# A change to a kernel

A Trainium2 kernel in raw Bass. Each change is traced through the code before it is run; then its result is given, and at the end why.

## The inputs

The reference program's inputs, by name, type and shape:

~~~text
L0_attn_x: float32 [1, 4096, 256]
L0_attn_ln_w: float32 [256]
L0_attn_ln_b: float32 [256]
L0_attn_W_in: float32 [256, 768]
L0_attn_conv_w: float32 [384, 3]
L0_attn_A: float32 [16, 16]
L0_attn_Bm: float32 [16, 384]
L0_attn_Cm: float32 [384, 16]
L0_attn_W_out: float32 [384, 256]
L0_ffn_sim_matrix: float32 [256, 16]
L0_ffn_gates: float32 [16]
L0_ffn_q_proj: float32 [16, 256, 128]
L0_ffn_k_proj: float32 [16, 256, 128]
L0_ffn_v_proj: float32 [16, 256, 128]
L0_ffn_o_proj: float32 [16, 128, 256]
L0_c: float32 [1, 256]
L0_wmod: float32 [256, 1536]
~~~

## The kernel

This version passes the check below. Parts that the changes do not touch are left out, as marked.

~~~python
from contextlib import ExitStack
import concourse.bass as bass
from concourse import mybir
F32 = mybir.dt.float32
F32R = mybir.dt.float32r
ALU = mybir.AluOpType
ACT = mybir.ActivationFunctionType
AX_X = mybir.AxisListType.X
def adaln_block_kernel(nc, x, ln_w, ln_b, w_in, conv_w, a_mat, a_mat_t, bm_t, cm_t, w_out,
                       sim, gates, q_proj, k_proj, v_proj, o_proj, cond, wmod, out):
    P = 128
    N, C = x.shape
# ... lines 13 to 15 left out
    S = a_mat.shape[0]
    TAPS = conv_w.shape[1]
    E, _, H = q_proj.shape
    BT = 512
    TT = BT // P
# ... lines 21 to 38 left out
    def upto(i, p, per, k=0):
        return i * (2 * per) + (p * per + k)
    def wait(eng, sem, value):
        if not isinstance(value, int) or value > 0:
            eng.wait_ge(sem, value)
    class Link:
# ... lines 45 to 49 left out
        def done(self, ins):
            ins.then_inc(self.sem, 1)
            self.n += 1
        def wait(self):
            self.eng.wait_ge(self.sem, self.base + self.n)
# ... lines 55 to 67 left out
    with ExitStack() as whole:
        def alloc(stack):
            def sb(name, shape, dt=F32):
                return stack.enter_context(nc.sbuf_tensor(name, shape, dt))
# ... lines 72 to 74 left out
        sb = alloc(whole)
# ... lines 76 to 82 left out
        ps = whole.enter_context(nc.psum_tensor("ps", [P, 8, 512], F32))
# ... lines 84 to 138 left out
        sb = alloc(one)
# ... lines 140 to 293 left out
        PAIRS = E // 2
# ... lines 295 to 315 left out
        with nc.Block() as block:
            @block.sync
            def _(sp):
# ... lines 319 to 390 left out
                def slot(i, p, ahead):
# ... lines 392 to 402 left out
                    if ahead == 0:
                        for g in range(NB - 1):
# ... lines 405 to 422 left out
                            for n in range(*OP_GROUPS[g // 2] if g % 2 else (0, 0)):
                                store_o(n)
                                if n + 3 < PAIRS:
# ... lines 426 to 430 left out
            def _(pool):
# ... lines 432 to 447 left out
                def inv_std(i, p, n):
                    pool.wait_ge(mv_ready, upto(i, p, 2, n + 1))
                    link_a.done(nc.gpsimd.tensor_tensor(var_eps[:, n], mv[:, n, :, 1], eps[:], ALU.add))
# ... lines 451 to 460 left out
                def second_norm(i, p):
                    link_b.block(i, p)
                    pool.wait_ge(mv2_ready, upto(i, p, 1, 1))
                    link_b.done(nc.gpsimd.tensor_tensor(var_eps[:, 2], mv[:, 2, :, 1], eps[:], ALU.add))
                    link_b.wait()
                    nc.gpsimd.tensor_tensor(rs[:, 2], var_eps[:, 2], minus_half[:], ALU.pow).then_inc(rs2_ready, 1)
                def residual(i, p):
# ... lines 468 to 473 left out
                    nc.gpsimd.tensor_tensor(x2, xt, hb, ALU.add).then_inc(r_ready, 1)
# ... lines 475 to 477 left out
                def row_norms(i, p):
# ... lines 479 to 481 left out
                    link_b.done(nc.gpsimd.tensor_scalar(sumsq[:], sumsq[:], 1e-24, None, ALU.max))
# ... lines 483 to 541 left out
            def _(act):
# ... lines 543 to 568 left out
                def data_out(i, p, first=False):
                    wait(act, conv_ready, upto(i, p, 1, 0))
                    wait(act, u_ready, upto(i, p, 1, 0))
                    if first:
                        act.wait_ge(mod_mm, 3)
                        nc.scalar.mul(data[:, :, 0:TAPS - 1], ident[:, 0:FI * (TAPS - 1)].rearrange(
# ... lines 575 to 582 left out
                def evacuate_projection(f0, f1, i, p):
                    for f in range(f0, f1):
                        act.wait_ge(proj_mm, upto(i, p, 2 * FI, f + 1))
                        src = ps[:, X0 + (f + 2) % 3, :]
                        if f < FI:
                            nc.scalar.copy(data[:, f, TAPS - 1:], src)
                            nc.scalar.mul(cv[:, f], src, cw[:, f, TAPS - 1:TAPS]).then_inc(proj_evac, 1)
# ... lines 590 to 661 left out
                data_out(0, 0, first=True)
# ... lines 663 to 717 left out
            def _(dve):
# ... lines 719 to 726 left out
                def stats(src, n, chain):
                    for t in range(TT):
                        ins = nc.vector.bn_stats(bst[:, n, t], src[:, t])
                    chain.done(ins)
# ... lines 731 to 739 left out
                def modulate(dst, src, n, first):
                    for t in range(TT):
                        ins = nc.vector.scalar_tensor_tensor(out=dst[:, t], in0=src[:, t], scalar=mv[:, n, t, 0:1],
                                                             in1=modv[:, first], op0=ALU.subtract, op1=ALU.mult)
                    return ins
                def shift(dst, n, second):
                    for t in range(TT):
                        ins = nc.vector.scalar_tensor_tensor(out=dst[:, t], in0=dst[:, t], scalar=rs[:, n, t:t + 1],
                                                             in1=modv[:, second], op0=ALU.mult, op1=ALU.add)
                    return ins
                def norm_piece(n, i, p):
# ... lines 751 to 754 left out
                    elif n == 1:
                        wait(dve, r_ready, upto(i, p, 1, 0))
                        dve.wait_ge(mv_ready, upto(i, p, 2, 1))
                        link.done(modulate(hb, xt, 0, 1))
                    elif n == 2:
                        link.wait()
                        dve.wait_ge(rs_ready, upto(i, p, 2, 1))
                        link.done(shift(hb, 0, 0))
# ... lines 763 to 769 left out
                def conv_piece(j, i, p):
# ... lines 771 to 775 left out
                    for f in range(FI):
                        ins = nc.vector.scalar_tensor_tensor(out=cv[:, f], in0=data[:, f, j:j + BT],
                                                             scalar=cw[:, f, j:j + 1], in1=cv[:, f],
                                                             op0=ALU.mult, op1=ALU.add)
                    if j < TAPS - 2:
                        taps.done(ins)
                    else:
                        ins.then_inc(conv_ready, 1)
                def carry_in(i, p):
                    dve.wait_ge(scan_in, upto(i, p, 16, 16))
                    dve.wait_ge(carry_mm, upto(i, p, 1, 0))
                    tt(scan_s[0][0:S, 0:1], scan_s[0][0:S, 0:1], ps[0:S, X2, 0:1], ALU.add
                       ).then_inc(carry_added, 1)
                def scan_step(k, i, p):
# ... lines 790 to 792 left out
                    tt(scan_s[(k + 1) % 2][:], scan_s[k % 2][:], ps[:, X0, (k % 2) * GT:(k % 2 + 1) * GT], ALU.add
# ... lines 794 to 805 left out
                def op(ins):
                    more.done(ins)
                out_ps = ps[:, X0:X0 + 2, :].rearrange("p b (t c) -> p (b t) c", c=C)
                def x2_piece(n, i, p):
                    if n == 0:
# ... lines 811 to 813 left out
                        tt(x2, x2, out_ps, ALU.add).then_inc(x2_ready, 1)
# ... lines 815 to 836 left out
                def route_piece(n, i, p):
# ... lines 838 to 864 left out
                    elif n == 4:
                        link.wait()
                        op(nc.vector.scalar_tensor_tensor(out=lg_rest[:], in0=first_hot[:], scalar=-1e30,
                                                          in1=lg[:], op0=ALU.mult, op1=ALU.add))
# ... lines 869 to 880 left out
                    elif n == 7:
                        link.wait()
                        op(tt(pick[:], pick[:], first_hot[:], ALU.add))
# ... lines 884 to 886 left out
                        op(tt(pick[:], pick[:], hard[:], ALU.add))
                    elif n == 8:
# ... lines 889 to 892 left out
                        op(tr(w_sum[:], pick[:], AX_X, ALU.add))
# ... lines 894 to 937 left out
                pre.done(tt(c_sig[:], c_sig[:], c_col[:], ALU.mult))
# ... lines 939 to 941 left out
                pre.done(ins)
                dve.wait_ge(mod_mm, 1)
                ts(modv[:, 1], ps[:, X0, C:2 * C], 1.0, None, ALU.add)
                pre.done(nc.vector.tensor_copy(modv[:, 0], ps[:, X0, 0:C]))
# ... lines 946 to 951 left out
                ts(modv[:, 4], ps[:, X2, 0:C], 1.0, None, ALU.add)
# ... lines 953 to 957 left out
                for blk in (powers[:, 0, pad:], powers_t[:, 0]):
                    ins = tt(blk, blk, ident[:], ALU.add)
# ... lines 960 to 964 left out
                pre.done(tt(sim_sq[:], simt, simt, ALU.mult))
# ... lines 966 to 969 left out
                pre.done(ins)
                pre.wait()
                for n, g in enumerate((2, 5)):
                    nc.vector.scalar_tensor_tensor(out=modv[:, g], in0=modv[:, g], scalar=-1.0,
                                                   in1=modv[:, g], op0=ALU.mult, op1=ALU.max)
                    ins = ts(g_tmp[:, n], g_tmp[:, n], -1.0, None, ALU.add)
                pre.done(ins)
# ... lines 977 to 1024 left out
                def slot(i, p, ahead):
                    c, a = following(i, p), (i + 1, p)
                    dve.wait_ge(w_ready, upto(i, p, 1, 1))
                    for s in range(STEPS):
# ... lines 1029 to 1035 left out
                        else:
                            dve.wait_ge(moe_acc, upto(i, p, STEPS, s))
                            nc.vector.scalar_tensor_tensor(out=dst, in0=src, scalar=w, in1=dst,
                                                           op0=ALU.mult, op1=ALU.add).then_inc(moe_acc, 1)
# ... lines 1040 to 1060 left out
            def _(pe):
# ... lines 1062 to 1101 left out
                def input_term(i, p, first=False):
                    pe.wait_ge(u_ready, upto(i, p, 1, 1))
                    pe.wait_ge(proj_evac, upto(i, p, 2 * FI, 2 * FI))
                    if not first:
# ... lines 1106 to 1116 left out
                def scan_piece(k, i, p, first=False):
# ... lines 1118 to 1120 left out
                    elif first:
# ... lines 1122 to 1188 left out
                pe.wait_ge(bu_ready, 1)
                n2_transposes(0, 1)
                pe.wait_ge(col_ss, 1)
                next_power(8)
                pe.wait_ge(pow_ready, SCAN)
                for k in range(SCAN):
                    scan_piece(k, 0, 0, first=True)
                for f in range(FI):
                    project(f, 0, 1, early=True)
                pe.wait_ge(parts_ready, 1)
                pe.wait_ge(wout_ready, 1)
                pe.wait_ge(proj_evac, 3 * FI)
                y_piece(0, 0, 2)
                out_piece(0, 0)
                for f in range(FI, 2 * FI):
                    project(f, 0, 1, early=True)
                input_term(0, 1, first=True)
                pe.wait_ge(bu_ready, 2)
                h2_transposes(0, 0)
                pe.wait_ge(sn_ready, 1)
                logits_piece(0, 0)
                pe.wait_ge(w_lo_ready, E)
                def slot(i, p, ahead):
                    c, a = following(i, p), (i + 1, p)
                    pe.wait_ge(xlo_ready, upto(i, p, 1, 1))
                    for s in range(STEPS):
                        t, e = divmod(s, E)
                        wait(pe, moe_acc, upto(i, p, STEPS, s - MOE_BANKS + 1))
                        rows = slice(t * P, (t + 1) * P)
                        for k in range(KC):
                            for n, (x_part, w_part) in enumerate(((xt_hi, w_hi), (xt_hi, w_lo), (xt_lo, w_hi))):
                                ins = nc.tensor.matmul(
                                    ps[:, s % MOE_BANKS, 0:H3], x_part[p][:, k, rows],
                                    w_part[:, k, e].rearrange("p t h -> p (t h)"),
                                    start=(k == 0 and n == 0), stop=(k == KC - 1 and n == 2))
                        ins.then_inc(moe_mm, 1)
                        if s == 4 and not (isinstance(i, int) and 2 * i + p == 0):
                            qk_transposes(*before(i, p), TT - 1)
                        if e == 4 and t:
                            qk_transposes(i, p, t - 1)
                        r = s - late(i, p)
                        if ahead:
                            if r == 0:
                                carry_piece(*c)
                            if r in SCAN_AT:
                                scan_piece(SCAN_AT[r], *c)
                            if r == PE_Y:
                                y_piece(*c, ahead)
                            if r == PE_OUT:
                                out_piece(*c)
                            if r == PE_TRANSPOSE_H2:
                                h2_transposes(*c)
                            if r == PE_LOGITS:
                                logits_piece(*c)
                        if ahead >= 2:
                            if r == PE_TRANSPOSE_N2:
                                n2_transposes(*a)
                            if PE_PROJECT <= r < PE_PROJECT + 2 * FI:
                                project(r - PE_PROJECT, *a)
                            if r == PE_BU:
                                input_term(*a)
                        if not ahead and s >= MAX_FROM and (s - MAX_FROM) % 2 == 0 and (s - MAX_FROM) // 2 < MAX_EARLY:
                            max_piece((s - MAX_FROM) // 2)
                    if ahead == 0:
                        qk_transposes(i, p, TT - 1)
                slots(pe, slot)
        one.close()
        three = whole.enter_context(ExitStack())
        sb = alloc(three)
        v_lo = sb("v_lo", [P, NT, H], F32R)
        o_hi = sb("o_hi", [P, E, C], F32R)
        o_lo = sb("o_lo", [P, E, C], F32R)
        PB = 3
        pf = sb("pf", [P, PB, BT])
        p_hi = sb("p_hi", [P, PB, BT], F32R)
        p_lo = sb("p_lo", [P, PB, BT], F32R)
        rest = memory_rest[:]
        p_sum = rest[:, 0:2 * BT].rearrange("p (q n) -> p q n", q=2)
        ot_hi = sb("ot_hi", [P, 2, BT], F32R)
        ot_lo = sb("ot_lo", [P, 2, BT], F32R)
# ... lines 1269 to 1278 stand in the diff
        neg_max_ready = sem("neg_max_ready")
        diag_ready = sem("diag_ready")
        shift_mm = sem("shift_mm")
        shift_ready = sem("shift_ready")
        seeded = sem("seeded")
        act_scaled = sem("act_scaled")
        act_summed = sem("act_summed")
        s_mm = sem("s_mm")
        pf_ready = sem("pf_ready")
        p_hi_ready = sem("p_hi_ready")
        p_lo_ready = sem("p_lo_ready")
        p_summed = sem("p_summed")
        pv_mm = sem("pv_mm")
        sum_mm = sem("sum_mm")
        inv_sum_ready = sem("inv_sum_ready")
        w_out_ready = sem("w_out_ready")
        ot_hi_ready = sem("ot_hi_ready")
        ot_lo_ready = sem("ot_lo_ready")
        o_mm = sem("o_mm")
        y_acc = sem("y_acc")
        yo_ready = sem("yo_ready")
        x2_in = [sem(f"x2_in{t}") for t in range(TT)]
        tail_scaled = sem("tail_scaled")
        tail_summed = sem("tail_summed")
        tail_acc = sem("tail_acc")
        out_done = [sem("out_done0"), sem("out_done1")]
        S_BANK, MAX_BANK, O_BANK, Y_BANK = 0, 2, 3, 5
        MAX_BANKS = (MAX_BANK, 7)
        SUM_BANK = Y_BANK
        MAX_AT, n = {}, 0
        for j in range(NT):
            MAX_AT[j] = [n + m for m in range(2 if j % 3 == 0 else 1) if n + m < NT] if j >= 4 else []
            n += len(MAX_AT[j])
        MAX_DONE = max(j for j in range(NT) if MAX_AT[j]) + 1
        LAG = 2
        assert TT * PAIRS == NT and TT * KG == NT
        TAIL_BANKS = (5, 6, 0, 1, 2, 7)
        act_part = p_sum[:, 0].rearrange("p (a c) -> p a c", a=2)
        class Split:
            def __init__(self, act_pairs):
                self.act_pairs = act_pairs
                self.act_per_tile = len(act_pairs)
                self.dve_first = min(n for n in range(PAIRS) if n not in act_pairs)
                self.adds = 2 * len(act_pairs) - 1
                self.act_per_block = TT * len(act_pairs)
                self.dve_per_block = 2 * (NT - self.act_per_block)
            def by_act(self, j):
                return j % PAIRS in self.act_pairs
            def n_act(self, j):
# ... lines 1328 to 1334 stand in the diff
            start()
            body(0, 0, True, False)
            body(0, 1, False, False)
            with eng.Fori(1, NB // 2 - 1) as i:
                body(i, 0, False, False)
                body(i, 1, False, False)
            body(NB // 2 - 1, 0, False, False)
            body(NB // 2 - 1, 1, False, True)
            finish()
        with nc.Block() as block:
            @block.sync
            def _(sp):
                for g in range(NB):
                    sp.wait_ge(v_out, 32 * (g + 1) * TT if g < NB - 1 else 32 * (NT - TT) + 16 * TT)
                    sp.dma_start(v_lo[:, g * TT:(g + 1) * TT, :].bitcast(F32),
                                 tok_view(v_dram[1])[:, g * TT:(g + 1) * TT, :]).then_inc(vlo_in[g], 16)
                for l, part in enumerate((o_hi, o_lo)):
                    for n in range(3):
                        sp.wait_ge(op_out[n], 32 * len(range(n, PAIRS, 3)))
                    sp.dma_start(part[:].bitcast(F32), o_dram[l]).then_inc(o_in, 16)
                ov = tok_view(out)
                x2v = tok_view(x2_dram)
                def load_x2(i, p, t):
                    sp.dma_start(x2b[:, t:t + 1], x2v[:, tiles(i, p, t), :]).then_inc(x2_in[t], 16)
                def outputs(i, p, last=False):
                    for t in range(TT):
                        sp.wait_ge(yo_ready, upto(i, p, TT, t + 1))
                        sp.dma_start(ov[:, tiles(i, p, t), :], yo[:, t % 2:t % 2 + 1, :]).then_inc(out_done[t % 2], 16)
                        if not last:
                            load_x2(*following(i, p), t)
                for t in range(TT):
                    load_x2(0, 0, t)
                outputs(0, 0)
                outputs(0, 1)
                with sp.Fori(1, NB // 2 - 1) as i:
                    outputs(i, 0)
                    outputs(i, 1)
                outputs(NB // 2 - 1, 0)
                outputs(NB // 2 - 1, 1, last=True)
                for n in range(2):
                    sp.wait_ge(out_done[n], 16 * NB * TT // 2)
            @block.gpsimd
# ... lines 1377 to 1399 stand in the diff
                        pool.wait_ge(pf_ready, upto(i, p, NT, j + 1))
                        if j == 0:
                            wait(pool, sum_mm, upto(i, p, 1, -1))
                            apart(pool)
                            nc.gpsimd.tensor_copy(p_sum[:, p], pf[:, 0]).then_inc(p_summed, 1)
                        else:
                            pool.wait_ge(p_summed, upto(i, p, NT, j))
                            nc.gpsimd.tensor_tensor(p_sum[:, p], p_sum[:, p], pf[:, j % PB], ALU.add
                                                    ).then_inc(p_summed, 1)
                        if not first:
                            if j >= LAG and MAIN.by_act(j - LAG):
                                add_halves(*before(i, p), j - LAG)
                            if j % PAIRS == LAG + 1 and j >= PAIRS:
                                finish_tile(*before(i, p), j // PAIRS - 1)
                    if not first:
                        for j in range(NT - LAG, NT):
                            if MAIN.by_act(j):
                                add_halves(*before(i, p), j)
                        finish_tile(*before(i, p), TT - 1)
                def finish():
                    done = 0
                    for j in range(NT):
                        if not TAIL.by_act(j):
                            continue
                        t, a = j // PAIRS, TAIL.n_act(j)
                        halves = [pf[:, a % PB, n * C:(n + 1) * C] for n in range(2)]
                        total = act_part[:, t % 2]
                        pool.wait_ge(tail_scaled, a + 1)
                        if j % PAIRS == TAIL.act_pairs[0]:
                            wait(pool, yo_ready, NT - TT + t - 1 if t >= 2 else 0)
                            nc.gpsimd.tensor_tensor(total, halves[0], halves[1], ALU.add).then_inc(tail_summed, 1)
                            done += 1
                        else:
                            for n in range(2):
                                pool.wait_ge(tail_summed, done)
                                nc.gpsimd.tensor_tensor(total, total, halves[n], ALU.add).then_inc(tail_summed, 1)
                                done += 1
                def start():
                    for n in range(3):
                        pool.wait_ge(op_out[n], 32 * len(range(n, PAIRS, 3)))
                cycle(pool, start, body, finish)
            @block.scalar
            def _(act):
                def load_q(i, p):
                    queries = bass.ds(i * (2 * BT) + p * BT, BT)
                    for l, q_part in enumerate((q_hi, q_lo)):
                        act.dma_start(q_part[:, p].bitcast(F32), qk_dram[l, :, 0, queries]).then_inc(q_in, 16)
                def build_diag(i, p):
                    act.wait_ge(neg_max_ready, upto(i, p, 1, 1))
                    for t in range(TT):
                        ins = nc.scalar.mul(shift_diag[:, t * P:(t + 1) * P], ident[:], neg_max[:, t:t + 1])
                    ins.then_inc(diag_ready, 1)
                def shift_out(i, p):
                    act.wait_ge(shift_mm, upto(i, p, 1, 1))
                    wait(act, seeded, upto(i, p, NT, 0))
                    nc.scalar.copy(shift_rows[:], ps[:, MAX_BANKS[0], :]).then_inc(shift_ready, 1)
                    act.wait_ge(shift_ready, upto(i, p, 1, 1))
                def seed(j):
                    nc.scalar.copy(ps[:, S_BANK + j % 2, :], shift_rows[:]).then_inc(seeded, 1)
                def scale_half(i, p, j):
                    t, pair = divmod(j, PAIRS)
                    m = MAIN.n_act(j)
# ... lines 1462 to 1473 stand in the diff
                    build_diag(0, 0)
                    shift_out(0, 0)
                    seed(0)
                    seed(1)
                    act.wait_ge(qk_out, 32 * NT)
                def body(i, p, first, last):
                    for j in range(NT):
                        if not last and j == MAX_DONE + 2:
                            build_diag(*following(i, p))
                        if not last and j == NT - 1:
                            shift_out(*following(i, p))
                            act.wait_ge(p_hi_ready, upto(i, p, NT, NT - 1))
                            seed(0)
                        act.wait_ge(s_mm, upto(i, p, NT, j + 1))
                        wait(act, p_summed, upto(i, p, NT, last_user(j)))
                        wait(act, p_lo_ready, upto(i, p, NT, last_user(j)))
                        wait(act, pv_mm, upto(i, p, NT, last_user(j)))
                        buf = j % PB
                        nc.scalar.activation(pf[:, buf], ps[:, S_BANK + j % 2, :], ACT.Exp, scale=SCALE
                                             ).then_inc(pf_ready, 1)
                        nc.scalar.activation(p_hi[:, buf], ps[:, S_BANK + j % 2, :], ACT.Exp, scale=SCALE
                                             ).then_inc(p_hi_ready, 1)
                        if j == 0 and not first and not last:
                            load_q(*following(i, p))
                        if not first and j >= LAG and MAIN.by_act(j - LAG):
                            scale_half(*before(i, p), j - LAG)
                        if j < NT - 2 or j == NT - 1 and not last:
                            act.wait_ge(p_hi_ready, upto(i, p, NT, j + 1))
                            seed((j + 2) % NT)
                    if not first:
                        for j in range(NT - LAG, NT):
                            if MAIN.by_act(j):
                                scale_half(*before(i, p), j)
                    act.wait_ge(pv_mm, upto(i, p, NT, NT))
                    wait(act, o_mm, upto(i, p, NT, -NT))
                    nc.scalar.copy(ot_hi[:, p], ps[:, O_BANK + p, :]).then_inc(ot_hi_ready, 1)
                def finish():
                    act.wait_ge(w_out_ready, NB)
                    act.wait_ge(p_summed, NB * NT)
                    act.wait_ge(p_lo_ready, NB * NT)
                    for j in range(NT):
                        if not TAIL.by_act(j):
                            continue
                        t, a = j // PAIRS, TAIL.n_act(j)
                        act.wait_ge(o_mm, (NB - 1) * NT + j + 1)
                        if a >= PB:
                            tile, of = divmod(a - PB, TAIL.act_per_tile)
                            act.wait_ge(tail_summed, tile * TAIL.adds + 2 * of + 1)
                        for n in range(2):
                            e = 2 * (j % PAIRS) + n
                            ins = nc.scalar.mul(pf[:, a % PB, n * C:(n + 1) * C],
                                                ps[:, TAIL_BANKS[j % len(TAIL_BANKS)], n * C:(n + 1) * C],
                                                w_out_s[:, 1, t, e:e + 1])
                        ins.then_inc(tail_scaled, 1)
                cycle(act, start, body, finish)
            @block.vector
            def _(dve):
                def max_piece(i, p, j):
                    dve.wait_ge(max_mm, upto(i, p, NT, j + 1))
                    t, g = divmod(j, KG)
                    nc.vector.tensor_reduce(mx[:, t, g:g + 1], ps[:, MAX_BANKS[j % 2], :], AX_X, ALU.max
                                            ).then_inc(max_red, 1)
                def max_all(i, p):
                    dve.wait_ge(max_red, upto(i, p, NT, NT))
                    wait(dve, diag_ready, upto(i, p, 1, 0))
                    nc.vector.tensor_reduce(neg_max[:], mx[:], AX_X, ALU.max, negate=True).then_inc(neg_max_ready, 1)
                def start():
                    for t in range(TT):
                        dve.wait_ge(max_mm, NT - TT + t + 1)
                        nc.vector.tensor_reduce(mx[:, t, KG - 1:KG], ps[:, MAX_BANK + t, :], AX_X, ALU.max
                                                ).then_inc(max_red, 1)
                    max_all(0, 0)
                def low_part(i, p, j):
                    dve.wait_ge(p_hi_ready, upto(i, p, NT, j + 1))
                    wait(dve, pv_mm, upto(i, p, NT, last_user(j)))
                    nc.vector.tensor_tensor(p_lo[:, j % PB], pf[:, j % PB], p_hi[:, j % PB].bitcast(F32),
                                            ALU.subtract).then_inc(p_lo_ready, 1)
                def accumulate(i, p, j):
                    t, pair = divmod(j, PAIRS)
                    dve.wait_ge(o_mm, upto(i, p, NT, j + 1))
                    for n in range(2):
                        e = 2 * pair + n
                        src, w = ps[:, Y_BANK + j % 2, n * C:(n + 1) * C], w_out_s[:, p, t, e:e + 1]
                        if pair == MAIN.dve_first and n == 0:
# ... lines 1558 to 1560 left out
                        else:
                            dve.wait_ge(y_acc, upto(i, p, MAIN.dve_per_block, MAIN.n_dve(j) + n))
                            so_far = y[:, t % 2]
                        nc.vector.scalar_tensor_tensor(out=y[:, t % 2], in0=src, scalar=w, in1=so_far,
                                                       op0=ALU.mult, op1=ALU.add).then_inc(y_acc, 1)
# ... lines 1566 to 1576 left out
                def body(i, p, first, last):
                    for j in range(NT + LAG):
# ... lines 1579 to 1585 left out
                        if not first:
# ... lines 1587 to 1590 left out
                            if j >= LAG and not MAIN.by_act(j - LAG):
                                accumulate(*before(i, p), j - LAG)
                def finish():
# ... lines 1594 to 1597 left out
                    def join(t, chain):
                        dve.wait_ge(tail_summed, (t + 1) * TAIL.adds)
                        dve.wait_ge(tail_acc, chain)
                        dve.wait_ge(out_done[t % 2], 16 * ((NT - TT + t) // 2))
                        nc.vector.tensor_tensor(yo[:, t % 2], y[:, t % 2], act_part[:, t % 2], ALU.add
                                                ).then_inc(yo_ready, 1)
                    for j in range(NT):
                        if TAIL.by_act(j):
                            continue
                        t, pair = divmod(j, PAIRS)
                        dve.wait_ge(o_mm, (NB - 1) * NT + j + 1)
                        for n in range(2):
# ... lines 1610 to 1612 left out
                            if pair == TAIL.dve_first and n == 0:
# ... lines 1614 to 1619 left out
                            nc.vector.scalar_tensor_tensor(out=y[:, t % 2], in0=src, scalar=w, in1=so_far,
                                                           op0=ALU.mult, op1=ALU.add).then_inc(tail_acc, 1)
# ... lines 1622 to 1627 left out
            def _(pe):
# ... lines 1629 to 1645 left out
                def values(i, p, j):
# ... lines 1647 to 1649 left out
                    dst, buf = ps[:, O_BANK + p, :], j % PB
# ... lines 1651 to 1653 left out
                def bank_freed(i, p, j):
                    if MAIN.by_act(j - 2):
                        wait(pe, act_scaled, upto(i, p, MAIN.act_per_block, MAIN.n_act(j - 1) if j >= 2 else
                                                  MAIN.n_act(NT + j - 1) - MAIN.act_per_block))
                    else:
                        wait(pe, y_acc, upto(i, p, MAIN.dve_per_block, MAIN.n_dve(j - 1) if j >= 2 else
                                             MAIN.n_dve(NT + j - 1) - MAIN.dve_per_block))
# ... lines 1661 to 1667 left out
                def project(i, p, j, tail=False):
                    t, pair = divmod(j, PAIRS)
# ... lines 1670 to 1672 left out
                    if tail:
                        held = j - len(TAIL_BANKS) + 1
                        if held > 0:
                            wait(pe, tail_acc, TAIL.n_dve(held))
                            wait(pe, tail_scaled, TAIL.n_act(held))
# ... lines 1678 to 1682 left out
                    dst = ps[:, TAIL_BANKS[j % len(TAIL_BANKS)] if tail else Y_BANK + j % 2, :]
# ... lines 1684 to 1696 left out
                def body(i, p, first, last):
                    for j in range(NT + LAG):
                        if first and j % TT == 0 and j < NT:
# ... lines 1700 to 1704 left out
                        if first and j % TT == LAG:
# ... lines 1706 to 1711 left out
                        if not first and j == 1:
                            sums(*before(i, p))
                        if not first and j >= LAG:
# ... lines 1715 to 1719 left out
                    if first:
# ... lines 1721 to 1750 left out
~~~

## The check

Each version is built for the chip and then run in the instruction-level simulator with its race detector on. The run must end, and the outputs must be finite and agree with the reference within bounds. A version can fail by a data race, a semaphore race, a deadlock, NaN or inf, wrong values, a read of memory that it has not written, or a refusal by the build. The simulator fills memory that was never written with NaN and refuses most reads of bytes that still belong to an earlier tile.

## Change 1, to the kernel above

~~~diff
--- before.py
+++ after.py
@@ -1269,10 +1269,12 @@
         neg_max = sb("neg_max", [P, TT])
         shift_diag = sb("shift_diag", [P, BT], F32R)
         shift_rows = sb("shift_rows", [P, BT])
-        act_half = sb("act_half", [P, PB, 2, C])
+        HALVES = 4
+        act_half = sb("act_half", [P, HALVES, 2, C])
         w_out_s = sb("w_out_s", [P, 2, TT, E])
-        y, yo, act_total = (rest[:, 2 * BT + n * 2 * C:2 * BT + (n + 1) * 2 * C].rearrange("p (a c) -> p a c", a=2)
-                            for n in range(3))
+        act_total = sb("act_total", [P, 2, 2 * C])
+        y, yo = (rest[:, 2 * BT + n * 2 * C:2 * BT + (n + 1) * 2 * C].rearrange("p (a c) -> p a c", a=2)
+                 for n in range(2))
         x2b = sb("x2b", [P, TT, C])
         o_in = sem("o_in")
         vlo_in = [sem(f"vlo_in{g}") for g in range(NB)]
@@ -1328,7 +1330,8 @@
                 return sum(self.by_act(m) for m in range(j))
             def n_dve(self, j):
                 return 2 * (j - self.n_act(j))
-        MAIN, TAIL = Split((1, 4, 6)), Split((0, 2, 4, 6))
+        MAIN, TAIL = Split((0, 2, 4, 6)), Split((0, 2, 4, 6))
+        FOLDS = MAIN.act_per_tile
         def last_user(j):
             return j - PB + 1 if j >= PB else max(m for m in range(NT) if m % PB == j) + 1 - NT
         def cycle(eng, start, body, finish):
@@ -1377,23 +1380,28 @@
             def _(pool):
                 def add_halves(i, p, j):
                     t, m = j // PAIRS, MAIN.n_act(j)
-                    first = j % PAIRS == MAIN.act_pairs[0]
-                    done = upto(i, p, TT * MAIN.adds, t * MAIN.adds + 2 * (m - t * MAIN.act_per_tile) - (not first))
-                    halves = [act_half[:, m % PB, n] for n in range(2)]
+                    of = m - t * MAIN.act_per_tile
+                    done = upto(i, p, TT * FOLDS, t * FOLDS + of - 1)
                     total = act_total[:, t % 2]
+                    scaled = [act_half[:, n % HALVES].rearrange("p a c -> p (a c)") for n in (m - 1, m)]
+                    if of == 0:
+                        return
                     pool.wait_ge(act_scaled, upto(i, p, MAIN.act_per_block, m + 1))
-                    if first:
+                    if of == 1:
                         wait(pool, yo_ready, upto(i, p, TT, t - 1))
-                        nc.gpsimd.tensor_tensor(total, halves[0], halves[1], ALU.add).then_inc(act_summed, 1)
+                        nc.gpsimd.tensor_tensor(total, scaled[0], scaled[1], ALU.add).then_inc(act_summed, 1)
                     else:
-                        for n in range(2):
-                            pool.wait_ge(act_summed, done + n)
-                            nc.gpsimd.tensor_tensor(total, total, halves[n], ALU.add).then_inc(act_summed, 1)
+                        pool.wait_ge(act_summed, done)
+                        nc.gpsimd.tensor_tensor(total, total, scaled[1], ALU.add).then_inc(act_summed, 1)
+                    if of == MAIN.act_per_tile - 1:
+                        pool.wait_ge(act_summed, done + 1)
+                        nc.gpsimd.tensor_tensor(total[:, 0:C], total[:, 0:C], total[:, C:2 * C], ALU.add
+                                                ).then_inc(act_summed, 1)
                 def finish_tile(i, p, t):
                     pool.wait_ge(y_acc, upto(i, p, MAIN.dve_per_block, MAIN.n_dve((t + 1) * PAIRS)))
-                    pool.wait_ge(act_summed, upto(i, p, TT * MAIN.adds, (t + 1) * MAIN.adds))
+                    pool.wait_ge(act_summed, upto(i, p, TT * FOLDS, (t + 1) * FOLDS))
                     wait(pool, out_done[t % 2], upto(i, p, 16 * TT // 2, 16 * (t // 2)))
-                    nc.gpsimd.tensor_tensor(yo[:, t % 2], y[:, t % 2], act_total[:, t % 2], ALU.add
+                    nc.gpsimd.tensor_tensor(yo[:, t % 2], y[:, t % 2], act_total[:, t % 2, 0:C], ALU.add
                                             ).then_inc(yo_ready, 1)
                 def body(i, p, first, last):
                     for j in range(NT):
@@ -1462,12 +1470,12 @@
                     if j == MAIN.act_pairs[0]:
                         act.wait_ge(w_out_ready, upto(i, p, 1, 1))
                     act.wait_ge(o_mm, upto(i, p, NT, j + 1))
-                    held = m - PB
+                    held = m - HALVES
                     tile, of = divmod(held, MAIN.act_per_tile)
-                    wait(act, act_summed, upto(i, p, TT * MAIN.adds, tile * MAIN.adds + 2 * of + 1))
+                    wait(act, act_summed, upto(i, p, TT * FOLDS, tile * FOLDS + max(of, 1)))
                     for n in range(2):
                         e = 2 * pair + n
-                        ins = nc.scalar.mul(act_half[:, m % PB, n], ps[:, Y_BANK + j % 2, n * C:(n + 1) * C],
+                        ins = nc.scalar.mul(act_half[:, m % HALVES, n], ps[:, Y_BANK + j % 2, n * C:(n + 1) * C],
                                             w_out_s[:, p, t, e:e + 1])
                     ins.then_inc(act_scaled, 1)
                 def start():
~~~

### Trace

1. The diff by hunk.
   - Allocation: `act_half` goes from `PB` = 3 slots to `HALVES = 4`. `act_total` leaves `rest` for its own tensor `[P, 2, 2 * C]`. `y, yo` keep their `rest` offsets.
   - Split: `MAIN` goes from `(1, 4, 6)` to `(0, 2, 4, 6)`, with `FOLDS = MAIN.act_per_tile`.
   - Pool `add_halves`: whole 2C-wide pairs are summed, then the two halves are folded; `act_summed` is counted by `FOLDS`.
   - `finish_tile`: the new count, and it reads `act_total[:, t % 2, 0:C]`.
   - ACT `scale_half`: slot `m % HALVES` and a new `act_summed` wait.

2. Constants. `TT` is 512/128 = 4. `out_ps` views two banks of 512 as four tiles of C, so C = 256. MAIN pairs up to 6 and TAIL's `(0, 2, 4, 6)` fit PAIRS = 8, and `TT * PAIRS == NT` gives NT = 32. PAIRS = 8 is inferred. New MAIN: `act_per_tile` 4, `dve_first` 1, `act_per_block` 16, `dve_per_block` = 2*(32-16) = 32. FOLDS = 4, so `TT * FOLDS` = 16 per block.

3. Does the `act_summed` count equal FOLDS increments per tile? Tile with act pairs 0, 2, 4, 6, so `of` = 0..3:
   - `of` 0 returns with no increment.
   - `of` 1 adds slots m-1 and m: one increment.
   - `of` 2: one increment. `of` 3: one increment, plus the half fold: one more.
   The total is 4, which is FOLDS. The count is right, and `finish_tile` waits for (t+1)*4.

4. Are the in-place chains ordered on GpSimd? `done` = t*4 + of - 1. At `of` 2 it is t*4+1, the value after the first sum. At `of` 3 it is t*4+2, and the fold waits `done + 1` = t*4+3. The Trainium skill's GPSIMD reference warns that consecutive Pool instructions are no barrier between its cores; here every read of `total` has a semaphore wait on its writer. The fold writes `total[:, 0:C]` over its own first input, the same elements in place, with the second input in the disjoint half. All operands are fp32 in SBUF, which GpSimd may use.

5. Does returning at `of` 0 without a wait leave slot m-1 unguarded? At `of` 1 the wait is `act_scaled` at m+1. One `act_scaled` increment is issued per scaled pair, by ACT, and the PSUM page states that ScalarE's queue is strict FIFO, so count m+1 covers pair m-1 too. For m = 0 the Python list forms slot -1 % 4 = 3, but the function returns before using it. Closed.

6. Is an `act_half` slot overwritten before its fold reads it? `held = m - 4`, always the same place in the previous tile.
   - m = 4: held 0, tile 0, of 0: waits for 1. The sum of m = 0 and 1 is count 1. Correct.
   - m = 5: of 1, waits for 1. m = 6: of 2, waits for 2. m = 7: of 3, waits for 3, the add that reads slot 3.
   - m = 0..3: tile = -1, so values -4+1, -4+1, -4+2, -4+3, i.e. 13, 13, 14, 15 of the previous block. For block 0 they are negative integers and `wait` skips them; for i = 1, p = 0, `before` gives block 1 and 16-3 = 13. Correct.
   - m = 15: tile 2, of 3: 8+3 = 11, the add of m = 11. Correct.

7. Is `act_total` reused too soon? Tile t writes slot t % 2 after `yo_ready` at `upto(i, p, TT, t - 1)`. For t = 2 that is 1, so tile 0 has been finished. For t = 0 it is one short of the previous block's end, so tile 2 of that block is done, the last user of slot 0. For t = 1 the value is the whole previous block. First-block negatives skip. The 2C width is written entirely by `of` 1 before any read, so the new tensor is never read unwritten.

8. Could `act_summed` increments of adjacent tiles be unordered? Pool finishes tile 0 at j = 11 and waits for 4 there; tile 1's first increment is pair 2 (j = 10), handled at loop index 12. The last tile finishes at the body's end. Each next group therefore issues after a wait for the former's full count. Closed.

9. PSUM banks. Even pairs now all go to ACT, so ACT reads bank 5 and DVE bank 6. `bank_freed`:
   - j = 0: `by_act(-2)`: pair 6, true; `n_act(31) - 16` = 0, i.e. all earlier blocks.
   - j = 1: pair 7, DVE; `n_dve(32) - 32` = 0.
   - j = 2: `n_act(1)` = 1, j = 0 scaled. j = 3: `n_dve(2)` = 2, both halves of j = 1.
   - j = 31: pair 5 of the last tile, DVE; `n_dve(30)` = 30, all of j = 29. Correct.
   `SUM_BANK` is also bank 5. Its last earlier user, j = 30, was ACT's in the old split too, and its next user is still j = 0. The body of `sums` is left out.

10. DVE chain. `dve_first` = 1. Counts: j = 1, n = 0 starts; n = 1 waits `n_dve(1) + 1` = 1; j = 3 waits `n_dve(3)` = 2*(3-2) = 2 and then 3. Tile 1 begins at j = 9: `n_dve(9)` = 2*(9-5) = 8, after pairs 1, 3, 5, 7. Consistent. The opening branch (1558-1560) is left out, but it is keyed on `MAIN.dve_first`.

11. Does ACT taking j = 0 deadlock? ACT trip 2 calls `scale_half(before, 0)`, waiting `w_out_ready` and `o_mm` before it seeds score 4. The test `j == MAIN.act_pairs[0]` is true at j = 0, before any weight is read. PE calls `sums` at j = 1, and its j = 2 trip starts projections; score 2 was seeded at ACT trip 0, score 3 at trip 1. DVE's `low_part` at 2 needs `p_hi_ready`, issued before this scaling. DVE formerly needed the same weights at its own trip 2 for accumulate(0). No printed edge returns to seed 4.

12. Slot cycle between ACT and Pool: ACT trip 10 (m = 4) needs Pool trip 4; trip 14 (m = 6) needs Pool trip 6; trip 16 (m = 7) needs Pool trip 8. Pool trip j needs only ACT trip j or earlier. At Pool trip 11, tile 0 needs DVE's pair 7 at DVE trip 9. No cycle.

13. Tail: TAIL, `act_part`, `pf` and `tail_summed` are untouched, and `finish` uses neither `act_total` nor `act_half` in printed lines.

14. Space: `act_half` grows 2 KiB per partition (4*2*256*4 = 8 KiB against 6) and `act_total` adds 4 KiB. With 6 KiB of growth, the total cannot be formed because many allocations are left out; `one.close()` releases the earlier phase's tensors. This remains the residual doubt.

15. No fault survives. The riskiest access is ACT's overwrite of `act_half[:, m % HALVES]`, closed by `tile * FOLDS + max(of, 1)`; the next is the half fold, closed by `pool.wait_ge(act_summed, done + 1)`. What remains is SBUF room and unseen lines. The forecast is a pass.

Verdict before the run: it passes the check (chance of passing: 83 in 100).

### Result

The version passed the check. It also gave the right result on a Trainium2 chip.

## Why change 1 passed

A near version failed with a data race:

~~~text
RaceCondition: Single-core race (core 0)
WRITE(act_half) without proper synchronization with prior op READ(act_half) which is Pool instruction #264, but this WRITE is only synchronized with Pool instructions through #263.
Prior Instruction I-11680 :  PL TensorTensor wait:S[act_summed]>=14 out=[dt.float32@act_total_set+512:[[1024, 128], [1, 512]]] in=[dt.float32@act_total_set+512:[[1024, 128], [1, 512]], dt.float32@act_half_set:[[1536, 128], [1, 512]]] op=AluOpType.add  update:S[act_summed]++1
[cut]
~~~

From that version to this one:

~~~diff
--- before.py
+++ after.py
@@ -1270,5 +1270,6 @@
         shift_diag = sb("shift_diag", [P, BT], F32R)
         shift_rows = sb("shift_rows", [P, BT])
-        act_half = sb("act_half", [P, PB, 2, C])
+        HALVES = 4
+        act_half = sb("act_half", [P, HALVES, 2, C])
         w_out_s = sb("w_out_s", [P, 2, TT, E])
         act_total = sb("act_total", [P, 2, 2 * C])
@@ -1383,5 +1384,5 @@
                     done = upto(i, p, TT * FOLDS, t * FOLDS + of - 1)
                     total = act_total[:, t % 2]
-                    scaled = [act_half[:, n % PB].rearrange("p a c -> p (a c)") for n in (m - 1, m)]
+                    scaled = [act_half[:, n % HALVES].rearrange("p a c -> p (a c)") for n in (m - 1, m)]
                     if of == 0:
                         return
@@ -1470,10 +1471,10 @@
                         act.wait_ge(w_out_ready, upto(i, p, 1, 1))
                     act.wait_ge(o_mm, upto(i, p, NT, j + 1))
-                    held = m - PB
+                    held = m - HALVES
                     tile, of = divmod(held, MAIN.act_per_tile)
                     wait(act, act_summed, upto(i, p, TT * FOLDS, tile * FOLDS + max(of, 1)))
                     for n in range(2):
                         e = 2 * pair + n
-                        ins = nc.scalar.mul(act_half[:, m % PB, n], ps[:, Y_BANK + j % 2, n * C:(n + 1) * C],
+                        ins = nc.scalar.mul(act_half[:, m % HALVES, n], ps[:, Y_BANK + j % 2, n * C:(n + 1) * C],
                                             w_out_s[:, p, t, e:e + 1])
                     ins.then_inc(act_scaled, 1)
~~~

The easiest break is the `act_half` ring across a block boundary. Each block numbers its scaled pairs m = 0..15, and slot `m % HALVES` restarts with m, so `held = m - HALVES` names the slot's true previous user only if 16 is a multiple of the ring size. `HALVES = 4` gives 16 % 4 = 0: m = 0 reuses the slot of the previous block's m = 12, and its wait, 16 - 4 + 1 = 13, is that reader's count.

The near version kept `PB` = 3. There 16 % 3 = 1. Its m = 0 writes slot 0, last filled by m = 15 (15 % 3 = 0), but `held` = -3 stands for m = 13, so the wait is again 13. The message's Pool reader waits `act_summed>=14`, reads `act_half_set` at offset 0 and adds into `act_total_set+512`: tile 3, `of` = 3, m = 15, which raises the count to 15. The unsynchronised write is likely that m = 0 scaling; the message does not print it. The rule comes from the code's indexing. The old split had 12 pairs per block and 12 % 3 = 0, which protected `PB` there.

The trace in hindsight. The forecast was right. Step 6 decided it, with counts 13, 13, 14, 15 for m = 0..3 of a new block. It used the previous block's m = 12..15 as slot owners without stating that 16 % 4 = 0, the fact on which the near version fails. Step 2 inferred PAIRS = 8, and step 9 left `sums` unread. Step 11's absence of a cycle and step 14's space also rested partly on left-out lines. The pass settles the build, room and deadlock doubts, and the chip run separately gave the right result.

To carry over. When a ring index restarts each block, check that the number of uses per block is a multiple of the ring size; otherwise a wait computed from `m - slots` names the wrong previous user at the block boundary.
